# A change to a kernel

A Trainium2 kernel in raw Bass. Each change is traced through the code before it is run; then its result is given, and at the end why.

## The inputs

From the reference program:

~~~python
kernel_name = 'mk_decoder_preln_d2_seqx_r4_394c35'
~~~

The reference program's inputs, by name, type and shape:

~~~text
x: float32 [1, 2048, 256]
ctx_1024: float32 [1, 1601, 256]
L0_attn_w_attn: float32 [256, 768]
L0_attn_b_attn: float32 [768]
L0_attn_w_proj: float32 [256, 256]
L0_attn_b_proj: float32 [256]
L0_xattn_W_q: float32 [256, 256]
L0_xattn_b_q: float32 [256]
L0_xattn_W_k: float32 [256, 256]
L0_xattn_b_k: float32 [256]
L0_xattn_W_v: float32 [256, 256]
L0_xattn_b_v: float32 [256]
L0_xattn_W_o: float32 [256, 256]
L0_xattn_b_o: float32 [256]
L0_ffn_Wg: float32 [256, 8]
L0_ffn_bg: float32 [8]
L0_ffn_W1: float32 [8, 256, 1024]
L0_ffn_W2: float32 [8, 256, 1024]
L0_ffn_W3: float32 [8, 1024, 256]
L1_attn_W_qkv: float32 [256, 768]
L1_attn_b_qkv: float32 [768]
L1_attn_q_gamma: float32 [16]
L1_attn_q_beta: float32 [16]
L1_attn_k_gamma: float32 [16]
L1_attn_k_beta: float32 [16]
L1_attn_W_out: float32 [256, 256]
L1_attn_b_out: float32 [256]
L1_xattn_Wq: float32 [256, 256]
L1_xattn_bq: float32 [256]
L1_xattn_Wk: float32 [256, 256]
L1_xattn_bk: float32 [256]
L1_xattn_Wv: float32 [256, 256]
L1_xattn_bv: float32 [256]
L1_xattn_Wo: float32 [256, 256]
L1_xattn_bo: float32 [256]
L1_ffn_phi_w: float32 [2048, 256]
L1_ffn_phi_b: float32 [2048]
L1_ffn_expert_w: float32 [64, 256, 256]
L1_ffn_expert_b: float32 [64, 256]
~~~

## The kernel

This version passes the check below. Parts that the changes do not touch are left out, as marked.

~~~python
from contextlib import ExitStack
import concourse.bass as bass
from concourse import mybir
F32, BF16, I32, U32, U8 = (mybir.dt.float32, mybir.dt.bfloat16, mybir.dt.int32, mybir.dt.uint32,
                           mybir.dt.uint8)
ALU = mybir.AluOpType
ACT = mybir.ActivationFunctionType
X = mybir.AxisListType.X
P = 128
N = 2048
T = N // P
D = 256
DT = D // P
H = 16
HD = D // H
HALF_HEADS = P // HD
BANK = 512
# ... lines 18 to 24 left out
PARTS = 3
# ... lines 26 to 34 left out
        self.eng, self.sem, self.n = eng, sem, 0
# ... lines 36 to 39 left out
def wait(eng, sem, value):
    if not isinstance(value, int) or value > 0:
        eng.wait_ge(sem, value)
class Core:
    def __init__(self, nc, ctx):
        self.nc, self.ctx, self.n, self.sems = nc, ctx, 0, []
    def sb(self, ctx, name, shape, dt=F32):
        return ctx.enter_context(self.nc.sbuf_tensor(self.unique(name), shape, dt))
    def ps(self, ctx, name, shape, dt=F32):
        return ctx.enter_context(self.nc.psum_tensor(self.unique(name), shape, dt))
    def sem(self, name):
        self.sems.append(self.nc.alloc_semaphore(self.unique(name)))
        return self.sems[-1]
# ... lines 53 to 56 left out
    def dram(self, name, shape, dt=F32):
        return self.nc.dram_tensor(name, shape, dt, kind="Internal").ap()
# ... lines 59 to 77 left out
        def _(sp):
            sp.dma_start(c.x[:], x_in.rearrange("b (t p) d -> p (b t) d", p=P)).then_inc(x_loaded, 16)
            sp.wait_ge(x_loaded, 16)
# ... lines 81 to 125 left out
            def _(act):
                act.wait_ge(var_ready, T)
                nc.scalar.activation(root[:], mv[:, :, 1], ACT.Sqrt, bias=c.eps[:, 0:1]).then_inc(root_ready, 1)
def transpose_tiles(c, src, dst, tiles=T, rows=N, dt=F32, scale=None, bias=None):
# ... lines 130 to 132 left out
    with ExitStack() as s:
        slots = [c.ps(s, "tp", [P, BANK], dt) for _ in range(4)]
        turned, copied = c.sem("turned"), [c.sem("copied_dve"), c.sem("copied_act")]
        width = lambda g: min(4 * P, rows - 4 * P * g)
        with nc.Block() as block:
# ... lines 138 to 148 left out
            def copy(i, eng):
# ... lines 150 to 153 left out
                if bias is not None:
                    if i % 2:
                        ins = nc.scalar.activation(out, in_, ACT.Identity, scale=scale[:, h:h + 1],
                                                   bias=bias[:, h:h + 1])
# ... lines 158 to 168 left out
            def _(dve):
                for i in range(0, len(groups), 2):
                    copy(i, dve)
            @block.scalar
            def _(act):
                for i in range(1, len(groups), 2):
                    copy(i, act)
def norm_and_turn(c, src, dst, h):
    nc = c.nc
    groups = [(g, k) for g in range(T // 4) for k in range(DT)]
    with ExitStack() as s:
# ... lines 180 to 182 left out
        stats_done, var_ready, root_ready, rstd_ready, normed, turned, copied = (
# ... lines 184 to 199 left out
            def _(act):
                act.wait_ge(var_ready, T)
                nc.scalar.activation(root[:], mv[:, :, 1], ACT.Sqrt, bias=c.eps[:, 0:1]).then_inc(root_ready, 1)
                for i, (g, k) in enumerate(groups):
                    act.wait_ge(turned, i + 1)
                    nc.scalar.activation(dst[:, k, g * BANK:(g + 1) * BANK], slots[i % 4][:], ACT.Copy).then_inc(copied, 1)
                act.wait_ge(copied, len(groups))
# ... lines 207 to 221 left out
def quantize(c, src, dst, tiles, cols, group, rows_first=False, fold=1.0):
    nc = c.nc
    G, B = cols // group, cols // P
    with ExitStack() as s:
# ... lines 226 to 236 left out
        chain, cmax_ready, turned = c.sem("chain"), c.sem("cmax_ready"), c.sem("turned")
# ... lines 238 to 297 left out
    loaded = [c.sem("loaded_sp"), c.sem("loaded_act")]
# ... lines 299 to 306 left out
        def _(sp):
            send(sp, 0)
        @block.scalar
        def _(act):
            send(act, 1)
def row_of(vec, n):
    return vec.rearrange("(o n) -> o n", o=1).to_broadcast([P, n])
def project_tokens(c, lhs, rhs, bias, width, tiles, rows, dst, scale=None, residual=None):
    nc = c.nc
    spans = [(o, min(BANK, width - o)) for o in range(0, width, BANK)]
    with ExitStack() as s:
        slots = [c.ps(s, "prod", [P, len(spans) * BANK]) for _ in range(8 // len(spans) // 2)]
        K = len(slots)
        temp = c.sb(s, "temp", [P, 2, width])
        multiplied, added, chain = c.sem("multiplied"), c.sem("added"), c.sem("chain")
# ... lines 322 to 351 left out
def transposed_to_dram(c, srcs):
    nc = c.nc
    jobs = [(n, h, g) for n in range(len(srcs)) for h in range(DT) for g in range(T // 4)]
    per_half = T // 4
    with ExitStack() as s:
        slots = [c.ps(s, "tp", [P, 4 * P], BF16) for _ in range(4)]
        stage = c.sb(s, "stage", [P, len(srcs), DT, N], BF16)
        turned, copied, stored = c.sem("turned"), c.sem("copied"), c.sem("stored")
        with nc.Block() as block:
            @block.tensor
            def _(pe):
                for i, (n, h, g) in enumerate(jobs):
                    if i >= 4:
                        pe.wait_ge(copied, i - 3)
                    for t in range(4):
                        last = pe.transpose(slots[i % 4][:, t * P:(t + 1) * P],
                                            srcs[n][0][:, 4 * g + t, h * P:(h + 1) * P], c.identb[:])
                    last.then_inc(turned, 1)
            @block.vector
            def _(dve):
                for i, (n, h, g) in enumerate(jobs):
                    dve.wait_ge(turned, i + 1)
                    dve.tensor_copy(stage[:, n, h, g * BANK:(g + 1) * BANK], slots[i % 4][:]).then_inc(copied, 1)
            @block.sync
            def _(sp):
                for n, (_, op) in enumerate(srcs):
                    for h in range(DT):
                        sp.wait_ge(copied, (n * DT + h + 1) * per_half)
                        for e in range(HALF_HEADS):
                            sp.dma_start(op[0:HD, h * HALF_HEADS + e, :],
                                         stage[e * HD:(e + 1) * HD, n, h, :]).then_inc(stored, 16)
                sp.wait_ge(stored, 16 * len(srcs) * H)
def split_rows(c, values, rows):
    nc = c.nc
    W = H * T
    rows = [r.rearrange("h (t q) -> (h t) q", q=P) for r in rows]
    with ExitStack() as s:
# ... lines 389 to 392 left out
        chain, parted, turned, copied, stored = (c.sem("chain"), c.sem("parted"), c.sem("turned"),
                                                 c.sem("copied"), c.sem("stored"))
# ... lines 395 to 406 left out
            def _(pe):
                pe.wait_ge(parted, 1)
                for i in range(PARTS):
                    for b in range(W // P):
                        last = pe.transpose(turned_ps[:, i, b, :], part[:, i, b * P:(b + 1) * P], c.identb[:])
                last.then_inc(turned, 1)
            @block.sync
            def _(sp):
                sp.wait_ge(copied, 1)
                for i in range(PARTS):
                    sp.dma_start(rows[i].rearrange("(b r) q -> r b q", r=P), turned_sb[:, i, :, :]).then_inc(stored, 16)
                sp.wait_ge(stored, 16 * PARTS)
# ... lines 419 to 439 left out
        last = pe.matmul(ring[:, shift + a:shift + b], still[:, t * P:(t + 1) * P], moving[:, a:b],
                         start=True, stop=not has_diag)
# ... lines 442 to 454 left out
def causal_stats(c, operands, low, sums):
# ... lines 456 to 459 left out
    jobs = []
# ... lines 461 to 463 left out
    U = len(jobs)
    places, holders = ring_of_banks(jobs)
    START = -min(holders)
    with ExitStack() as s:
# ... lines 468 to 470 left out
        loaded = [c.sem("loaded0"), c.sem("loaded1")]
        scored, maxed, summed = c.sem("scored"), c.sem("maxed"), c.sem("summed")
# ... lines 473 to 477 left out
            def _(sp):
                load_head_pairs(sp, (q_sb, k_sb), operands, R1, loaded, scored, U)
# ... lines 480 to 489 left out
            def _(dve):
                with dve.Fori(0, H // 2) as g:
                    for par in range(2):
                        for u, job in enumerate(jobs):
                            dve.wait_ge(scored, g * (2 * U) + (par * U + u + 1))
                            dve.tensor_reduce(low[:, column(g, par, job)], ring[:, places[u] + job[1]:places[u] + job[2]],
                                              X, ALU.max, negate=True).then_inc(maxed, 1)
# ... lines 497 to 506 left out
def causal_maxima(c, operands, rows, by_key, out):
# ... lines 508 to 510 left out
    jobs = by_size[3] + [job for pair in zip(by_size[2], by_size[0]) for job in pair] + by_size[1]
    places, holders = ring_of_banks(jobs)
    START = -min(holders)
    with ExitStack() as s:
# ... lines 515 to 517 left out
        loaded = [c.sem("loaded0"), c.sem("loaded1")]
        scored, maxed = c.sem("scored"), c.sem("maxed")
        with nc.Block() as block:
            @block.sync
            def _(sp):
                load_head_pairs(sp, (q_sb, k_sb), operands, rows, loaded, scored, T)
# ... lines 524 to 543 left out
def causal_weights(c, operands, values32, out_rows):
# ... lines 545 to 553 left out
    U, LAG, S, W = len(units), 2, 3, 6
# ... lines 555 to 557 left out
        (_, lo, hi), (_, lo2, hi2) = unit
# ... lines 559 to 563 left out
        _, lo, hi, at = segment
# ... lines 565 to 567 left out
    with ExitStack() as s:
# ... lines 569 to 576 left out
        loaded = [c.sem("loaded0"), c.sem("loaded1")]
        scored, exped, clipped, used = c.sem("scored"), c.sem("exped"), c.sem("clipped"), c.sem("used")
        staged, stored = c.sem("staged"), [c.sem("stored0"), c.sem("stored1")]
# ... lines 580 to 687 left out
def layer0_attention(c, w_attn, b_attn, w_proj, b_proj, upto=None):
# ... lines 689 to 693 left out
    with ExitStack() as s:
# ... lines 695 to 697 left out
        with ExitStack() as s1:
            wq = c.sb(s1, "wq", [P, DT, 3 * D], BF16)
            hT = c.sb(s1, "hT", [P, DT, N], BF16)
# ... lines 701 to 726 left out
        HT = H * T
# ... lines 728 to 730 left out
        top = c.sb(s, "top", [P, HT])
# ... lines 732 to 741 left out
                def _(dve):
                    run(dve, "dve")
                @block.scalar
                def _(act):
                    run(act, "act")
                @block.gpsimd
                def _(pool):
                    run(pool, "pool")
# ... lines 750 to 784 left out
def rows_to_dram(c, values, out):
    nc = c.nc
    W = H * T
    with ExitStack() as s:
        ps = c.ps(s, "turned", [P, W // P, P])
        sb = c.sb(s, "turned", [P, W // P, P])
        turned, copied, stored = c.sem("turned"), c.sem("copied"), c.sem("stored")
        with nc.Block() as block:
            @block.tensor
            def _(pe):
                for b in range(W // P):
                    last = pe.transpose(ps[:, b, :], values[:, b * P:(b + 1) * P], c.identf[:])
                last.then_inc(turned, 1)
            @block.vector
            def _(dve):
                dve.wait_ge(turned, 1)
                dve.tensor_copy(sb[:], ps[:]).then_inc(copied, 1)
            @block.sync
            def _(sp):
                sp.wait_ge(copied, 1)
                sp.dma_start(out.rearrange("h (t q) -> (h t) q", q=P).rearrange("(b r) q -> r b q", r=P),
                             sb[:]).then_inc(stored, 16)
                sp.wait_ge(stored, 16)
# ... lines 808 to 821 left out
            def _(dve):
                line = Line(dve, chain)
                line(dve.tensor_tensor(oT[:], oT[:], by_query[:], ALU.mult))
                line(dve.tensor_reduce(col[:], oT[:], X, ALU.max, apply_absolute_value=True))
                ceil_pow2(line, dve, col[:], cl[:], cs[:])
                line(dve.reciprocal(ci[:], col[:]))
# ... lines 828 to 842 left out
        project_tokens(c, oqT, wp, bias, D, T, N, c.x, scale=row, residual=c.x)
# ... lines 844 to 850 left out
def transpose_tiles_back(c, src, dst, scale):
    nc = c.nc
    with ExitStack() as s:
        slots = [c.ps(s, "tp", [P, 2 * D]) for _ in range(4)]
        scaled, turned, copied = c.sem("scaled"), c.sem("turned"), c.sem("copied")
        with nc.Block() as block:
            @block.scalar
            def _(act):
                for h in range(DT):
                    nc.scalar.activation(src[:, h, :], src[:, h, :], ACT.Copy, scale=scale[:, h:h + 1]).then_inc(scaled, 1)
# ... lines 861 to 872 left out
            def _(dve):
                for i in range(T // 2):
                    dve.wait_ge(turned, i + 1)
                    dve.tensor_copy(dst[:, 2 * i:2 * i + 2, :],
                                    slots[i % 4][:].rearrange("p (t d) -> p t d", t=2)).then_inc(copied, 1)
def project_features(c, lhs, rhs, bias, cols, dst, scale=1.0):
    nc = c.nc
    jobs = [(h, o, min(BANK, cols - o)) for h in range(DT) for o in range(0, cols, BANK)]
    with ExitStack() as s:
# ... lines 882 to 884 left out
        added = [c.sem("added_dve"), c.sem("added_act")]
        with nc.Block() as block:
# ... lines 887 to 905 left out
            def _(act):
                act.wait_ge(bias_ready, 1)
                for i in range(1, len(jobs), 2):
                    h, o, w = jobs[i]
                    act.wait_ge(multiplied, i + 1)
                    nc.scalar.activation(dst[:, h, o:o + w], slots[i % 4][:, 0:w], ACT.Identity,
                                         bias=scaled[:, h:h + 1], scale=scale).then_inc(added[1], 1)
# ... lines 913 to 915 left out
    jobs = [(h, o, min(step, cols - o)) for h in range(DT) for o in range(0, cols, step)]
# ... lines 917 to 921 left out
        high, middle, rested, low, stored = (c.sem("high"), c.sem("middle"), c.sem("rested"), c.sem("low"),
                                             c.sem("stored"))
        with nc.Block() as block:
            @block.scalar
            def _(act):
                for i, (h, o, w) in enumerate(jobs):
                    nc.scalar.activation(part[:, i, order[0], 0:w], src[:, h, o:o + w], ACT.Copy).then_inc(high, 1)
# ... lines 929 to 939 left out
            def _(pool):
                for i, (h, o, w) in enumerate(jobs):
                    pool.wait_ge(middle, i + 1)
                    pool.tensor_tensor(part[:, i, order[2], 0:w], rest[:, i % 2, 0:w], part[:, i, order[1], 0:w],
                                       ALU.subtract).then_inc(low, 1)
            @block.sync
            def _(sp):
                for i, (h, o, w) in enumerate(jobs):
                    sp.wait_ge(low, i + 1)
                    sp.dma_start(rows[h, :, :, o:o + w].rearrange("a p n -> p a n"),
                                 part[:, i, :, 0:w]).then_inc(stored, 16)
                sp.wait_ge(stored, 16 * J)
# ... lines 952 to 970 left out
        def _(dve):
            for dst, src in pairs:
                dve.tensor_copy(dst[:, :, :].rearrange("p t (e h) -> p t h e", e=HD),
                                src[:, :, :].rearrange("p t (h e) -> p t h e", e=HD)).then_inc(ordered, 1)
            dve.wait_ge(ordered, len(pairs))
# ... lines 976 to 978 left out
def cross_attention(c, q_parts, k_parts, values, out_rows):
# ... lines 980 to 988 left out
    with ExitStack() as s:
# ... lines 990 to 999 left out
        turned = [c.sb(s, "turned", [P, PARTS, 32], BF16) for _ in range(3)]
        stage = [c.sb(s, "stage", [P, BANK]) for _ in range(3)]
        loaded, shift_stored, shift_loaded, stored = ([c.sem(f"{n}{i}") for i in range(3)] for n in
                                                      ("loaded", "shift_stored", "shift_loaded", "stored"))
        a_scored, a_maxed, scored, exped, used = (c.sem(n) for n in ("a_scored", "a_maxed", "scored", "exped", "used"))
# ... lines 1005 to 1170 left out
def attention_output(c, sums, w, bias):
    nc = c.nc
    inverse_rows = c.dram(c.unique("inverse_rows"), [H, N])
    with ExitStack() as s:
# ... lines 1175 to 1177 left out
        totals_loaded, inverted, stored, weighted = (c.sem(n) for n in ("totals_loaded", "inverted", "stored", "weighted"))
# ... lines 1179 to 1190 left out
            def _(act):
                for h, (dst, src) in enumerate(sums_by_head(sums, oT)):
                    act.dma_start(dst, src).then_inc(sums_loaded[h // HALF_HEADS], 16)
# ... lines 1194 to 1202 left out
        project_tokens(c, oT, w, bias, D, T, N, c.x, residual=c.x)
# ... lines 1204 to 1208 left out
        def _(dve):
            dve.memset(out[:, :, :, HD:2 * HD], 1.0).then_inc(filled, 1)
            dve.tensor_copy(out[:, :, :, 0:HD], v[:].rearrange("p t (h e) -> p h t e", e=HD)).then_inc(placed, 1)
            dve.wait_ge(filled, 1)
            dve.wait_ge(placed, 1)
# ... lines 1214 to 1218 left out
        def _(pool):
            pool.memset(buf, 0.0).then_inc(zeroed, 1)
            pool.wait_ge(zeroed, 1)
def by_feature(dst, v):
    return [(dst[:, h:h + 1], v.rearrange("(h p o) -> h p o", p=P, o=1)[h]) for h in range(DT)]
def cross_layer(c, name, ctx_in, ws, bs, transposed):
# ... lines 1225 to 1228 left out
    with ExitStack() as s:
# ... lines 1230 to 1233 left out
        jobs = list(fills) + [(bv[:], row_of(bs[2], D)), (bo[:], row_of(bs[3], D))]
# ... lines 1235 to 1261 left out
        with ExitStack() as s1:
            hT = c.sb(s1, "hT", [P, DT, N])
# ... lines 1264 to 1276 left out
def route(c, gates, scatter_at, gather_at, weight):
    nc = c.nc
    with ExitStack() as s:
# ... lines 1280 to 1286 left out
        before = c.sb(s, "before", [P, T, E])
# ... lines 1288 to 1294 left out
        gap_ready, ratio_ready, topped = c.sem("gap_ready"), c.sem("ratio_ready"), c.sem("topped")
# ... lines 1296 to 1298 left out
            def _(pool):
                pool.iota(number_i[:], pattern=[[1, E]], base=0, channel_multiplier=0).then_inc(numbered, 1)
                pool.iota(token_i[:], pattern=[[P, T]], base=0, channel_multiplier=1).then_inc(numbered, 1)
            @block.tensor
            def _(pe):
                pe.wait_ge(labelled, 1)
                pe.matmul(counts[:], c.triu[:], label[:], start=True, stop=True)
                pe.matmul(totals[:], c.onesb[:], label[:], start=True, stop=True).then_inc(counted, 1)
            @block.scalar
            def _(act):
                act.wait_ge(gap_ready, 1)
                nc.scalar.activation(ratio[:], gap[:], ACT.Exp).then_inc(ratio_ready, 1)
# ... lines 1311 to 1354 left out
        def _(pool):
            for scatter, a, rows, b in jobs:
                at = bass.IndirectOffsetOnAxis(ap=rows, axis=0)
                pool.indirect_dma_start(out=a, out_offset=at if scatter else None, in_=b,
                                        in_offset=None if scatter else at).then_inc(moved, 16)
            pool.wait_ge(moved, 16 * len(jobs))
# ... lines 1361 to 1364 left out
def experts(c, slots_in, buffers, weights, loaded, slots_out):
# ... lines 1366 to 1369 left out
    with ExitStack() as s:
# ... lines 1371 to 1377 left out
        turn_ps = [c.ps(s, "turn", [P, BANK]) for _ in range(2)]
# ... lines 1379 to 1381 left out
        stored = [c.sem("stored0"), c.sem("stored1")]
        turned, placed, multiplied, tanhed, gated, joined, summed, copied = (
            c.sem(n) for n in ("turned", "placed", "multiplied", "tanhed", "gated", "joined", "summed", "copied"))
# ... lines 1385 to 1393 left out
        with nc.Block() as block:
# ... lines 1395 to 1422 left out
            def _(pe):
                def turn(g, par):
# ... lines 1425 to 1451 left out
                def step(g, par):
                    widen(g, par)
                    if not (isinstance(g, int) and g * 2 + par == E - 1):
                        turn(g + par, 1 - par)
                    narrow(g, par)
                turn(0, 0)
                pairs(pe, step)
            @block.scalar
            def _(act):
                def step(g, par):
                    e = g * 2 + par
                    for m in range(MH):
                        act.wait_ge(multiplied, e * MH + (m + 1))
                        wait(act, gated, e * MH + (m - 1))
                        nc.scalar.activation(tanh[m % 2][:], a_ps[m % 2][:, 0:CAP], ACT.Tanh, scale=0.5)\
                            .then_inc(tanhed, 1)
                    for i, n in enumerate(sizes):
                        act.wait_ge(summed, e * ST + (i + 1))
                        if i == 0:
                            wait(act, stored[par], g * (16 * (1 + (part > 0))))
                        nc.scalar.activation(out_sb[par][0:n, i, :], out_ps[(par * ST + i) % 2][0:n, 0:D], ACT.Copy)\
                            .then_inc(copied, 1)
                pairs(act, step)
            @block.vector
            def _(dve):
                def place(g, par):
                    e = g * 2 + par
                    for h in range(DT):
                        dve.wait_ge(turned, e * DT + (h + 1))
                        dve.tensor_copy(rowsT[par][:, h, :], turn_ps[h % 2][:, 0:CAP]).then_inc(placed, 1)
                def step(g, par):
                    e = g * 2 + par
                    for m in range(MH):
                        dve.wait_ge(tanhed, e * MH + (m + 1))
                        wait(dve, joined, e * MH + (m - 1))
                        dve.scalar_tensor_tensor(gate[m % 2][:], tanh[m % 2][:], 1.0, a_ps[m % 2][:, 0:CAP],
                                                 ALU.add, ALU.mult).then_inc(gated, 1)
                        dve.wait_ge(gated, e * MH + (m + 1))
                        if m == 0:
                            wait(dve, summed, (e - 1) * ST)
# ... lines 1492 to 1497 left out
def expert_layer(c, wg, bg, w1, w2, w3):
    nc = c.nc
    slots_in = c.dram("slots_in", [E * CAP + 2 * N, D])
    slots_out = c.dram("slots_out", [E * CAP + 1, D])
    with ExitStack() as s:
# ... lines 1503 to 1508 left out
        with ExitStack() as s1:
            h = c.sb(s1, "h", [P, T, D])
            hT = c.sb(s1, "hT", [P, DT, N])
# ... lines 1512 to 1520 left out
                def _(sp):
                    for e in range(2):
                        expert_weights(sp, buffers, (w1, w2, w3), e, e, expert_loaded)
            norm_and_turn(c, c.x, hT, h)
            project_tokens(c, hT, wg_sb, bg_sb, E, T, N, gates)
# ... lines 1526 to 1528 left out
        with ExitStack() as s1:
            y = [c.sb(s1, "y", [P, T, D]) for _ in range(2)]
            gathered, added = [c.sem("gathered0"), c.sem("gathered1")], c.sem("added")
            with nc.Block() as block:
                @block.gpsimd
                def _(pool):
                    for k in range(2):
                        for t in range(T):
                            at = bass.IndirectOffsetOnAxis(ap=gather_at[k][:, t:t + 1], axis=0)
                            pool.indirect_dma_start(out=y[k][:, t, :], out_offset=None, in_=slots_out,
                                                    in_offset=at).then_inc(gathered[k], 16)
                @block.vector
                def _(dve):
                    for k in range(2):
                        dve.wait_ge(gathered[k], 16 * T)
                        for t in range(T):
                            if k:
                                dve.wait_ge(added, t + 1)
                            dve.scalar_tensor_tensor(c.x[:, t, :], y[k][:, t, :], weight[k][:, t:t + 1], c.x[:, t, :],
                                                     ALU.mult, ALU.add).then_inc(added, 1)
WIN = 2 * P
def window_maxima(c, q_parts, k_parts, shift):
    nc = c.nc
    GT = N // WIN
    G = T // GT
    with ExitStack() as s:
        q_sb = [c.sb(s, "q_sb", [SR, N], BF16) for _ in range(2)]
        k_sb = [c.sb(s, "k_sb", [SR, N], BF16) for _ in range(2)]
        slots = [c.ps(s, "score", [P, GT, WIN]) for _ in range(2)]
        loaded = [c.sem("loaded0"), c.sem("loaded1")]
        scored, maxed = c.sem("scored"), c.sem("maxed")
        with nc.Block() as block:
            @block.sync
            def _(sp):
                def loads(head, par, products):
                    wait(sp, scored, products)
# ... lines 1565 to 1571 left out
            def _(pe):
                with pe.Fori(0, H // 2) as g:
                    for par in range(2):
                        pe.wait_ge(loaded[par], (g + 1) * (16 * PAIR_LOADS))
                        for i in range(G):
# ... lines 1577 to 1587 left out
                            last.then_inc(scored, 1)
            @block.vector
            def _(dve):
                dve.sem_inc(maxed, 2)
                with dve.Fori(0, H // 2) as g:
                    for par in range(2):
                        for i in range(G):
                            n = par * G + i
                            dve.wait_ge(scored, g * (2 * G) + (n + 1))
                            dve.tensor_reduce(shift[:, bass.ds(g * (2 * T) + n * GT, GT)], slots[n % 2][:], X, ALU.max,
                                              negate=True).then_inc(maxed, 1)
def window_weights(c, q_parts, k_parts, shift_rows, values, out_rows):
    nc = c.nc
    KT = 4
    U, LAG, S = T // KT, 2, 2
    HEAD_PAIRS = H // 2
    LOADS = PAIR_LOADS + 2
    with ExitStack() as s:
# ... lines 1606 to 1608 left out
        slots = [c.ps(s, "score", [P, KT, WIN]) for _ in range(S)]
        sums = [c.ps(s, "sums", [P, BANK]) for _ in range(2)]
        probs = [c.sb(s, "probs", [P, KT, WIN]) for _ in range(S)]
        stage = [c.sb(s, "stage", [P, BANK]) for _ in range(2)]
        loaded = [c.sem("loaded0"), c.sem("loaded1")]
        stored = [c.sem("stored0"), c.sem("stored1")]
        scored, exped, used, staged, ones_set = (c.sem(n) for n in ("scored", "exped", "used", "staged", "ones_set"))
# ... lines 1616 to 1620 left out
        with nc.Block() as block:
            @block.sync
            def _(sp):
                def loads(head, par, products):
                    wait(sp, used, products)
# ... lines 1626 to 1646 left out
            def _(pe):
                def score(g, i):
# ... lines 1649 to 1651 left out
                    wait(pe, exped, g * (2 * U) + (i - S + 1))
# ... lines 1653 to 1658 left out
                    last.then_inc(scored, 1)
                def add_up(g, i):
                    par, u, slot = i // U, i % U, i % S
                    pe.wait_ge(exped, g * (2 * U) + (i + 1))
                    if u == 0:
                        wait(pe, staged, g * 2 + (par - 1))
# ... lines 1665 to 1673 left out
                    last.then_inc(used, 1)
# ... lines 1675 to 1684 left out
            def _(act):
                def pair(g, last):
                    for i in range(2 * U):
                        u, slot = i % U, i % S
                        act.wait_ge(scored, g * (2 * U) + (i + 1))
                        wait(act, used, g * (2 * U) + (i - S + 1))
                        end = KT * WIN - (P if u == U - 1 else 0)
                        flat = lambda a: a[:].rearrange("p k w -> p (k w)")[:, 0:end]
                        nc.scalar.activation(flat(probs[slot]), flat(slots[slot]), ACT.Exp).then_inc(exped, 1)
                pairs(act, pair)
            @block.vector
            def _(dve):
                def pair(g, last):
                    for par in range(2):
                        dve.wait_ge(used, g * (2 * U) + U * (par + 1))
                        wait(dve, stored[par], g * 16)
                        dve.tensor_copy(stage[par][:], sums[par][:]).then_inc(staged, 1)
                pairs(dve, pair)
def head_norm(c, a, out, gamma, beta, fold):
    nc = c.nc
    HT = H * T
    with ExitStack() as s:
# ... lines 1707 to 1710 left out
        over = lambda x: x[:, :, None].to_broadcast([P, HT, HD])
        with nc.Block() as block:
            @block.vector
            def _(dve):
                line = Line(dve, chain)
                line(dve.tensor_reduce(mean[:], by_head(a), X, ALU.add))
                line(dve.tensor_scalar(mean[:], mean[:], -1.0 / HD, None, ALU.mult))
                dve.tensor_tensor(by_head(a), by_head(a), over(mean), ALU.add).then_inc(centred, 1)
# ... lines 1719 to 1721 left out
                line(dve.tensor_reduce(var[:], by_head(square), X, ALU.add))
# ... lines 1723 to 1730 left out
            def _(act):
                act.wait_ge(centred, 1)
                nc.scalar.activation(square[:], a[:, :, :], ACT.Square).then_inc(squared, 1)
                act.wait_ge(var_ready, 1)
                nc.scalar.activation(root[:], var[:], ACT.Sqrt, bias=c.eps[:, 0:1]).then_inc(root_ready, 1)
def window_layer(c, w_qkv, b_qkv, q_gamma, q_beta, k_gamma, k_beta, w_out, b_out):
    nc = c.nc
    q_parts = c.dram("w_q_parts", [PARTS * HD, H, N], BF16)
    k_parts = c.dram("w_k_parts", [PARTS * HD, H, N], BF16)
    shift_rows = c.dram("w_shift_rows", [PARTS, H, N], BF16)
    sums = c.dram("w_sums", [H, P, BANK])
    with ExitStack() as s:
        wo, bo = c.sb(s, "wo", [P, DT, D]), c.sb(s, "bo", [P, D])
        values = c.sb(s, "values", [P, H, T, 32])
        with ExitStack() as s1:
# ... lines 1746 to 1752 left out
            with ExitStack() as s2:
                hT = c.sb(s2, "hT", [P, DT, N])
                v = c.sb(s2, "v", [P, T, D])
                norm_and_turn(c, c.x, hT, v)
                for i, dst in enumerate((*qk, v)):
                    project_tokens(c, hT, w[:, :, i * D:(i + 1) * D], b[:, i * D:(i + 1) * D], D, T, N, dst)
                values_with_ones(c, v, values, T)
            for i, parts in enumerate((q_parts, k_parts)):
                with ExitStack() as s2:
                    gamma, beta = affine[2 * i:2 * i + 2]
                    normed = c.sb(s2, "normed", [P, T, D])
                    head_norm(c, qk[i], normed, gamma, beta, (HD ** -0.5, 1.0)[i])
                    turned = c.sb(s2, "turned", [P, DT, N])
                    transpose_tiles(c, normed, turned, scale=gamma, bias=beta)
                    split_to_dram(c, turned, N, parts, (Q_ORDER, K_ORDER)[i])
        shift = c.sb(s, "shift", [P, H * T])
        window_maxima(c, q_parts, k_parts, shift)
        split_rows(c, shift[:], [shift_rows[i] for i in range(PARTS)])
        window_weights(c, q_parts, k_parts, shift_rows, values, sums)
        attention_output(c, sums, wo, bo)
NE = 64
NP = 32
SL = NE * NP
SLT = SL // P
SPT = P // NP
LOW_CLIP, HIGH_CLIP = -33000.0, 65000.0
def bias_rows(c, v, rows):
    nc = c.nc
    parts = c.dram("bias_parts", [PARTS, SL], BF16)
    with ExitStack() as s:
        a = c.sb(s, "a", [SLT, P])
        part = c.sb(s, "part", [SLT, PARTS, P], BF16)
        rest = c.sb(s, "rest", [SLT, 2, P])
        loaded, chain, stored = c.sem("loaded"), c.sem("chain"), c.sem("stored")
        with nc.Block() as block:
            @block.sync
            def _(sp):
                sp.dma_start(a[:], v.rearrange("(t q) -> t q", q=P)).then_inc(loaded, 16)
                sp.wait_ge(chain, 5)
                sp.dma_start(parts.rearrange("a (t q) -> t a q", q=P), part[:]).then_inc(stored, 16)
                sp.wait_ge(stored, 16)
                sp.dma_start(rows[:], parts).then_inc(loaded, 16)
                sp.wait_ge(loaded, 32)
            @block.vector
            def _(dve):
                line = Line(dve, chain)
                dve.wait_ge(loaded, 16)
                line(dve.tensor_copy(part[:, 0, :], a[:]))
                line(dve.tensor_tensor(rest[:, 0, :], a[:], part[:, 0, :], ALU.subtract))
                line(dve.tensor_copy(part[:, 1, :], rest[:, 0, :]))
                line(dve.tensor_tensor(rest[:, 1, :], rest[:, 0, :], part[:, 1, :], ALU.subtract))
                line(dve.tensor_copy(part[:, 2, :], rest[:, 1, :]))
def logits(c, pe, out, hT, phiT, bias, t, first_col, cols):
    for o in range(0, cols, BANK):
        pe.matmul(out[:, o:o + BANK], c.onesb[0:PARTS, :], bias[:, first_col + o:first_col + o + BANK],
                  start=True, stop=False)
        for k in range(DT):
# ... lines 1810 to 1816 stand in the diff
    jobs = [(half, t) for half in range(2) for t in range(T)]
    ht = SLT // 2
    S, LAG = 4, 2
    with ExitStack() as s:
        lg = [c.ps(s, "logit", [P, W]) for _ in range(2)]
# ... lines 1822 to 1827 stand in the diff
        over = lambda a: a[:, :, None].to_broadcast([P, G, NP])
        with nc.Block() as block:
            @block.tensor
            def _(pe):
                def mix(i):
                    half, t = jobs[i]
                    pe.wait_ge(weighed, i + 1)
                    if t == 0 and half:
                        pe.wait_ge(out, 1)
                    for b in range(ht):
                        last = pe.matmul(acc[:, b, :], e[i % S][:, b * P:(b + 1) * P], h[:, t, :],
                                         start=(t == 0 and b % 2 == 0), stop=(t == T - 1), skip_group_check=True)
# ... lines 1840 to 1845 stand in the diff
                for i in range(len(jobs) - LAG, len(jobs)):
                    mix(i)
            @block.vector
            def _(dve):
                def shift(i):
                    b = i % S
                    dve.wait_ge(scored, i + 1)
                    dve.tensor_reduce(top[b][:], by(lg[i % 2]), X, ALU.max).then_inc(topped, 1)
                    dve.wait_ge(topped, i + 1)
                    wait(dve, used, i - S + 1)
                    dve.tensor_tensor(by(e[b]), by(lg[i % 2]), over(top[b]), ALU.subtract).then_inc(shifted, 1)
                def total_of(i):
                    b = i % S
                    dve.wait_ge(exped, i + 1)
                    dve.tensor_reduce(total[b][:], by(e[b]), X, ALU.add).then_inc(summed, 1)
                    dve.wait_ge(summed, i + 1)
                    dve.reciprocal(inverse[b][:], total[b][:]).then_inc(inverted, 1)
                def clip(half):
                    dve.wait_ge(used, (half + 1) * T)
                    dve.tensor_scalar(mixed[:, half * ht:(half + 1) * ht, :], acc[:], LOW_CLIP, HIGH_CLIP,
                                      ALU.max, ALU.min).then_inc(out, 1)
                for i in range(len(jobs)):
                    if i == T + LAG:
                        clip(0)
                    shift(i)
                    if i:
                        total_of(i - 1)
                total_of(len(jobs) - 1)
                clip(1)
# ... lines 1875 to 1882 stand in the diff
                    pool.wait_ge(inverted, i + 1)
                    pool.tensor_tensor(by(e[i % S]), by(e[i % S]), over(inverse[i % S]), ALU.mult).then_inc(weighed, 1)
def soft_experts(c, slotsT, w, bias, results):
    nc = c.nc
    B = 6
    with ExitStack() as s:
        w_sb = [c.sb(s, "w", [P, SPT * DT, D]) for _ in range(B)]
        pick = c.sb(s, "pick", [SPT, P])
        slots = [c.ps(s, "out", [P, D]) for _ in range(4)]
        loaded = [c.sem("loaded") for _ in range(B)]
        ones_set, picked, multiplied, copied = (c.sem(n) for n in ("ones_set", "picked", "multiplied", "copied"))
        with nc.Block() as block:
            @block.sync
            def _(sp):
                for i in range(SLT):
                    wait(sp, multiplied, i - B + 1)
                    sp.dma_start(w_sb[i % B][:], w[i * SPT:(i + 1) * SPT].rearrange("e (k p) n -> p (e k) n", p=P))\
                        .then_inc(loaded[i % B], 16)
# ... lines 1901 to 1910 left out
            def _(pe):
                pe.wait_ge(picked, 2)
                for i in range(SLT):
                    wait(pe, copied, i - 3)
                    pe.wait_ge(loaded[i % B], (i // B + 1) * 16)
                    pe.matmul(slots[i % 4][:], pick[:], bias[:, i, :], start=True, stop=False, skip_group_check=True)
                    for k in range(DT):
                        for j in range(SPT):
                            a = i * P + j * NP
                            last = pe.matmul(slots[i % 4][j * NP:(j + 1) * NP, :], slotsT[:, k, a:a + NP],
                                             w_sb[i % B][:, j * DT + k, :], start=False, stop=(k == DT - 1),
                                             skip_group_check=True)
                    last.then_inc(multiplied, 1)
            @block.vector
            def _(dve):
# ... lines 1926 to 1958 stand in the diff
                    pe.wait_ge(copied, (t + 1) * TG)
                    wait(pe, added, t - 1)
                    for st in range(SLT):
                        last = pe.matmul(y[t % 2][:, 0:D], eT[t % 2][:, st, :], results[:, st, :],
# ... lines 1963 to 1983 stand in the diff
                    dve.wait_ge(summed, t + 1)
                    dve.reciprocal(inverse[t % 2][:], total[t % 2][:]).then_inc(inverted, 1)
                def add(t):
                    dve.wait_ge(used, t + 1)
                    dve.tensor_tensor(c.x[:, t, :], y[t % 2][:, 0:D], c.x[:, t, :], ALU.add).then_inc(added, 1)
# ... lines 1989 to 1996 stand in the diff
                def copy(t):
                    wait(act, used, t - 1)
# ... lines 1999 to 2005 stand in the diff
                    act.wait_ge(shifted, t + 1)
                    nc.scalar.activation(e[t % 2][:], e[t % 2][:], ACT.Exp).then_inc(exped, 1)
                copy(T - 1)
            @block.gpsimd
            def _(pool):
                for t in range(T):
                    pool.wait_ge(inverted, t + 1)
                    pool.tensor_tensor(by(e[t % 2]), by(e[t % 2]), over(inverse[t % 2]), ALU.mult).then_inc(weighed, 1)
# ... lines 2014 to 2034 stand in the diff
            with nc.Block() as block:
                @block.scalar
                def _(act):
                    nc.scalar.activation(mixed[:], mixed[:], ACT.Tanh).then_inc(squashed, 1)
# ... lines 2039 to 2045 stand in the diff
    with nc.Block() as block:
        @block.sync
        def _(sp):
            sp.dma_start(out.rearrange("b (t p) d -> p (b t) d", p=P), c.x[:]).then_inc(stored, 16)
            sp.wait_ge(stored, 16)
def decoder(nc, a, out):
    with ExitStack() as ctx:
        c = Core(nc, ctx)
        setup(c, a["x"])
        layer0_attention(c, *(a[f"L0_attn_{n}"] for n in ("w_attn", "b_attn", "w_proj", "b_proj")))
        c.recycle()
        cross_layer(c, "c0", a["ctx_1024"], [a[f"L0_xattn_W_{n}"] for n in "qkvo"],
                    [a[f"L0_xattn_b_{n}"] for n in "qkvo"], False)
        c.recycle()
        expert_layer(c, *(a[f"L0_ffn_{n}"] for n in ("Wg", "bg", "W1", "W2", "W3")))
# ... lines 2061 to 2069 left out
def kernel(**inputs):
# ... lines 2071 to 2081 left out
    return run_bass_kernel_spmd(nc, [arrays], core_ids=[0]).results[0]["out_x"]
~~~

## The check

Each version is built for the chip and then run in the instruction-level simulator with its race detector on. The run must end, and the outputs must be finite and agree with the reference within bounds. A version can fail by a data race, a semaphore race, a deadlock, NaN or inf, wrong values, a read of memory that it has not written, or a refusal by the build. The simulator fills memory that was never written with NaN and refuses most reads of bytes that still belong to an earlier tile.

## Change 1, to the kernel above

~~~diff
--- before.py
+++ after.py
@@ -1810,7 +1810,7 @@
             last = pe.matmul(out[:, o:o + BANK], hT[:, k, t * P:(t + 1) * P],
                              phiT[:, k, first_col + o:first_col + o + BANK], start=False, stop=(k == DT - 1))
     return last
-def dispatch(c, h, hT, phiT, bias, mixed):
+def dispatch(c, h, hT, phiT, bias, mixed, logit_rows):
     nc = c.nc
     W = SL // 2
     G = W // NP
@@ -1822,6 +1822,8 @@
         acc = c.ps(s, "acc", [P, ht, D])
         e = [c.sb(s, "e", [P, W]) for _ in range(S)]
         top, total, inverse = ([c.sb(s, n, [P, G]) for _ in range(S)] for n in ("top", "total", "inverse"))
+        kept = [c.sb(s, "kept", [P, W]) for _ in range(2)]
+        copied, stored = c.sem("copied"), [c.sem("stored0"), c.sem("stored1")]
         scored, topped, shifted, exped, summed, inverted, weighed, used, out = (
             c.sem(n) for n in ("scored", "topped", "shifted", "exped", "summed", "inverted", "weighed", "used", "out"))
         by = lambda a: a[:].rearrange("p (g e) -> p g e", e=NP)
@@ -1840,6 +1842,7 @@
                     last.then_inc(used, 1)
                 for i, (half, t) in enumerate(jobs):
                     wait(pe, shifted, i - 1)
+                    wait(pe, copied, i - 1)
                     logits(c, pe, lg[i % 2], hT, phiT, bias, t, half * W, W).then_inc(scored, 1)
                     if i >= LAG:
                         mix(i - LAG)
@@ -1875,8 +1878,19 @@
             @block.scalar
             def _(act):
                 for i in range(len(jobs)):
+                    act.wait_ge(scored, i + 1)
+                    wait(act, stored[i % 2], i // 2 * 16)
+                    nc.scalar.activation(kept[i % 2][:], lg[i % 2][:], ACT.Copy).then_inc(copied, 1)
                     act.wait_ge(shifted, i + 1)
                     nc.scalar.activation(e[i % S][:], e[i % S][:], ACT.Exp).then_inc(exped, 1)
+            @block.sync
+            def _(sp):
+                for i, (half, t) in enumerate(jobs):
+                    sp.wait_ge(copied, i + 1)
+                    sp.dma_start(logit_rows[t * P:(t + 1) * P, half * W:(half + 1) * W], kept[i % 2][:])\
+                        .then_inc(stored[i % 2], 16)
+                for k in range(2):
+                    sp.wait_ge(stored[k], 16 * len(jobs) // 2)
             @block.gpsimd
             def _(pool):
                 for i in range(len(jobs)):
@@ -1926,33 +1940,40 @@
                 for i in range(SLT):
                     dve.wait_ge(multiplied, i + 1)
                     dve.tensor_copy(results[:, i, :], slots[i % 4][:]).then_inc(copied, 1)
-def combine(c, hT, phiT, bias, results):
-    nc = c.nc
-    with ExitStack() as s:
-        lg = c.ps(s, "logit", [P, SL])
-        turn = [c.ps(s, "turn", [P, BANK]) for _ in range(2)]
+def combine(c, logit_rows, results):
+    B, TS = 3, 4
+    nc = c.nc
+    with ExitStack() as s:
+        lg = [c.sb(s, "logit", [P, SL]) for _ in range(B)]
+        turn = [c.ps(s, "turn", [P, BANK]) for _ in range(TS)]
         y = [c.ps(s, "y", [P, BANK]) for _ in range(2)]
         e = [c.sb(s, "e", [P, SL]) for _ in range(2)]
         eT = [c.sb(s, "eT", [P, SLT, P]) for _ in range(2)]
         top, total, inverse = ([c.sb(s, n, [P, NP]) for _ in range(2)] for n in ("top", "total", "inverse"))
-        scored, topped, shifted, exped, summed, inverted, weighed, turned, copied, used, added = (
-            c.sem(n) for n in ("scored", "topped", "shifted", "exped", "summed", "inverted", "weighed", "turned", "copied", "used",
+        loaded = [c.sem(f"loaded{k}") for k in range(B)]
+        topped, shifted, exped, summed, inverted, weighed, turned, copied, used, added = (
+            c.sem(n) for n in ("topped", "shifted", "exped", "summed", "inverted", "weighed", "turned", "copied", "used",
                                "added"))
         by_number = lambda a: a[:].rearrange("p (n q) -> p q n", q=NP)
         by = lambda a: a[:].rearrange("p (n q) -> p n q", q=NP)
         over = lambda a: a[:, None, :].to_broadcast([P, NE, NP])
         TG = SLT // 4
         with nc.Block() as block:
+            @block.sync
+            def _(sp):
+                for t in range(T):
+                    wait(sp, shifted, t - B + 1)
+                    sp.dma_start(lg[t % B][:], logit_rows[t * P:(t + 1) * P, :]).then_inc(loaded[t % B], 16)
             @block.tensor
             def _(pe):
                 def turn_over(t):
                     pe.wait_ge(weighed, t + 1)
                     for g in range(TG):
                         n = t * TG + g
-                        wait(pe, copied, n - 1)
+                        wait(pe, copied, n - TS + 1)
                         for b in range(4):
                             st = 4 * g + b
-                            last = pe.transpose(turn[n % 2][:, b * P:(b + 1) * P], e[t % 2][:, st * P:(st + 1) * P],
+                            last = pe.transpose(turn[n % TS][:, b * P:(b + 1) * P], e[t % 2][:, st * P:(st + 1) * P],
                                                 c.identf[:])
                         last.then_inc(turned, 1)
                 def sum_up(t):
@@ -1963,21 +1984,18 @@
                                          start=(st == 0), stop=(st == SLT - 1))
                     last.then_inc(used, 1)
                 for t in range(T):
-                    wait(pe, shifted, t)
-                    logits(c, pe, lg, hT, phiT, bias, t, 0, SL).then_inc(scored, 1)
+                    turn_over(t)
                     if t:
-                        turn_over(t - 1)
                         sum_up(t - 1)
-                turn_over(T - 1)
                 sum_up(T - 1)
             @block.vector
             def _(dve):
                 def shift(t):
-                    dve.wait_ge(scored, t + 1)
-                    dve.tensor_reduce(top[t % 2][:], by_number(lg), X, ALU.max).then_inc(topped, 1)
+                    dve.wait_ge(loaded[t % B], (t // B + 1) * 16)
+                    dve.tensor_reduce(top[t % 2][:], by_number(lg[t % B]), X, ALU.max).then_inc(topped, 1)
                     dve.wait_ge(topped, t + 1)
                     wait(dve, turned, (t - 1) * TG)
-                    dve.tensor_tensor(by(e[t % 2]), by(lg), over(top[t % 2]), ALU.subtract).then_inc(shifted, 1)
+                    dve.tensor_tensor(by(e[t % 2]), by(lg[t % B]), over(top[t % 2]), ALU.subtract).then_inc(shifted, 1)
                 def total_of(t):
                     dve.wait_ge(exped, t + 1)
                     dve.tensor_reduce(total[t % 2][:], by_number(e[t % 2]), X, ALU.add).then_inc(summed, 1)
@@ -1989,8 +2007,9 @@
                 for t in range(T):
                     shift(t)
                     total_of(t)
-                    if t:
-                        add(t - 1)
+                    if t > 1:
+                        add(t - 2)
+                add(T - 2)
                 add(T - 1)
             @block.scalar
             def _(act):
@@ -1999,7 +2018,7 @@
                     for g in range(TG):
                         act.wait_ge(turned, t * TG + g + 1)
                         out = eT[t % 2][:, 4 * g:4 * g + 4, :].rearrange("p a b -> p (a b)")
-                        nc.scalar.activation(out, turn[g % 2][:], ACT.Copy).then_inc(copied, 1)
+                        nc.scalar.activation(out, turn[(t * TG + g) % TS][:], ACT.Copy).then_inc(copied, 1)
                 for t in range(T):
                     if t:
                         copy(t - 1)
@@ -2014,21 +2033,22 @@
 def soft_layer(c, phi_w, phi_b, expert_w, expert_b):
     nc = c.nc
     with ExitStack() as s:
-        hT = c.sb(s, "hT", [P, DT, N])
-        phiT = c.sb(s, "phiT", [P, DT, SL])
-        bias = c.sb(s, "bias", [PARTS, SL], BF16)
+        logit_rows = c.dram("logit_rows", [N, SL])
         expert_bias = c.sb(s, "expert_bias", [SPT, SLT, D])
         results = c.sb(s, "results", [P, SLT, D])
         with ExitStack() as s1:
             mixed = c.sb(s1, "mixed", [P, SLT, D])
             with ExitStack() as s2:
+                hT = c.sb(s2, "hT", [P, DT, N])
+                phiT = c.sb(s2, "phiT", [P, DT, SL])
+                bias = c.sb(s2, "bias", [PARTS, SL], BF16)
                 h, phi = c.sb(s2, "h", [P, T, D]), c.sb(s2, "phi", [P, SLT, D])
                 load(c, [(phi[:], phi_w.rearrange("(t p) d -> p t d", p=P)),
                          (expert_bias[:], expert_b.rearrange("(t j) d -> j t d", j=SPT))])
                 bias_rows(c, phi_b, bias)
                 transpose_tiles(c, phi, phiT)
                 norm_and_turn(c, c.x, hT, h)
-                dispatch(c, h, hT, phiT, bias, mixed)
+                dispatch(c, h, hT, phiT, bias, mixed, logit_rows)
             slotsT = c.sb(s1, "slotsT", [P, DT, SL])
             layernorm(c, mixed, mixed)
             squashed = c.sem("squashed")
@@ -2039,7 +2059,7 @@
                     act.wait_ge(squashed, 1)
             transpose_tiles(c, mixed, slotsT)
             soft_experts(c, slotsT, expert_w, expert_bias, results)
-        combine(c, hT, phiT, bias, results)
+        combine(c, logit_rows, results)
 def store_x(c, out):
     nc = c.nc
     stored = c.sem("stored")
~~~

### Trace

1. Hunks in order.
- `dispatch` gains `logit_rows`.
- It also gains two `kept` SBUF tiles [P, 1024] and the semaphores `copied`, `stored0` and `stored1`.
- PE adds `wait(pe, copied, i - 1)` before `logits`.
- ACT adds a copy of `lg[i % 2]` to `kept[i % 2]`, and a new SP block stores it.
- `combine` drops its logits matmuls. `lg` becomes three SBUF tiles [P, 2048], `turn` has four banks, and `scored` is replaced by `loaded[k]`.
- A new SP block in `combine` loads the rows, and the `turn` indices become `% TS`.
- The PE loop drops `wait(pe, shifted, t)` and turns t before summing t - 1.
- DVE delays `add` by one more trip.
- `soft_layer` makes a DRAM tensor [2048, 2048] and moves `hT`, `phiT` and `bias` into `s2`.

2. Space. During `dispatch` these 16 KiB items live per partition: `c.x`, `expert_bias`, `results`, `mixed`, `hT`, `phiT`, `h`, `phi` and the four `e` tiles, which makes 144 KiB. `bias` adds 4, `kept` 8 and the statistics 1.5, so about 157.5 KiB plus small constants. The Trainium skill's SBUF page gives about 208 KiB usable. In `combine`, `lg` takes 24, `e` 16, `eT` 16, and `c.x`, `expert_bias` and `results` 48, about 104 KiB. PSUM in `dispatch` is 2 x 2 banks for `lg` and 4 for `acc`, which is 8. In `combine` it is 4 + 2 = 6. Space holds.

3. Does a `kept` slot get overwritten before its store ends? ACT waits `stored[i % 2]` for `i // 2 * 16`. At i=0 and 1 there is no wait. At i=2 it needs stored0 >= 16, the store of job 0. At i=17 it needs stored1 >= 128, meaning eight odd jobs 1..15. At i=31 it needs 240, meaning fifteen stores. Only one store per semaphore is in flight, because the next copy of that parity waits for the previous store. The counts are therefore unambiguous.

4. Does SP finish? `16 * len(jobs) // 2` = 16 x 32 // 2 = 256, and each parity has 16 stores of 16. All logits have landed before the block ends. Rows `t * P` and columns `half * W` cover [2048, 2048] exactly once.

5. Can PE overwrite `lg` under the new copy? Job 2 writes `lg[0]` after shifted >= 1 and copied >= 1, which is the copy of job 0. Job 31 waits for 30, covering job 29. `wait(pe, copied, i - 1)` closes the write after read.

6. ACT and DVE both read `lg[i % 2]`. ACT has `act.wait_ge(scored, i + 1)`, then the copy. DVE has `dve.wait_ge(scored, i + 1)`, then `tensor_reduce`, then the subtraction. Nothing orders the copy against these two reads. At i=0 both engines start on the same two banks as soon as scored reaches 1. No bytes are written by either into PSUM, so this is no read-write hazard. The Trainium skill's PSUM page, however, counts reads against reads by two engines in one bank and quadrant as a collision on silicon. Whether the simulator's detector flags a pair of reads is not shown by any printed line. This suspicion stays open.

7. Can `dispatch` deadlock? ACT runs copy 0, exp 0, copy 1, exp 1. Copy i needs scored i+1, and exp i needs shifted i+1. PE at i=2 needs shifted 1 and copied 1, neither of which depends on logits 2. At the half change, DVE `clip(0)` before shift(18) waits used >= 16, which mix(15) gives after logits(17). That one needs shifted 16 and copied 16, both earlier. Mix(16) then needs `out` from that clip. SP waits on copies and, at the end, on its own stores. No cycle appears.

8. `combine` loads. SP at t=0..2 has no wait. At t=3 it needs shifted >= 1, so `lg[0]` is free. At t=15 it needs 13, the shift of 12. Both DVE reads of a slot lie before that increment, as topped is awaited before the subtraction. DVE waits `(t // B + 1) * 16`: t=3 needs loaded0 >= 32, and t=15 needs 96 from six loads 0, 3, 6, 9, 12, 15. One load per semaphore is in flight. The DRAM rows were written under the same handle in `dispatch`, whose SP awaited them.

9. `turn` slots. TG=4, so group n uses `turn[n % 4]`, and ACT uses `(t * TG + g) % TS`, the same. Group 4 waits copied >= 1 and group 63 waits 60; each covers group n - 4. In `eT`, `wait(act, used, t - 1)` at t=2 needs sum_up(0), and sum_up(t) waits copied `(t + 1) * TG`.

10. Does the new PE order deadlock? PE runs turn 0, turn 1, sum 0, turn 2, sum 1. Turn 1 needs weighed 2, hence exp(1). ACT reaches exp(1) after copy(0), which needs turned 4 from turn 0. DVE shift(2) needs turned >= 4, and total_of(2) needs exp(2), which follows copy(1) and needs turned 8 from turn 1. Then add(0) needs used 1, which sum 0 gives after copied 4. Trip 3: copy(2) needs turned 12 and used >= 1, and turn 2 follows sum 0. Sum 2 needs added >= 1, which trip 2 gave. Sum 3 follows turn 4 and needs added >= 2, which trip 3 gave. Last: trip 15 does add(13), then add(14) and add(15); sum 15 needs added >= 14. Every wait is met by earlier work.

11. Reuse of `e`, `inverse` and `y`. Shift(t) waits turned `(t - 1) * TG`, so turn_over(t - 2) has read `e[t % 2]`. That also implies Pool finished with `inverse[t % 2]`. `y[t % 2]` is guarded by `wait(pe, added, t - 1)`. The removed wait on shifted protected only the PSUM logits, which no longer exist.

12. Lifetimes and names. After `s2` closes, `hT`, `phiT` and `bias` have no reader, as `combine` no longer takes them. `slotsT` is filled by `transpose_tiles` before `soft_experts`. `"logit_rows"` is a fixed DRAM name like `"bias_parts"`, which the same layer also makes once per call. Operands are legal: ACT Copy reads fp32 PSUM into SBUF, and the DMAs touch only SBUF and DRAM.

13. Values. The copy keeps fp32 logits, and the matmul sequence per bank is the same as the one removed, so the outputs should match.

14. Weighing: all counts close, and no cycle or stale read is found. The riskiest new access is the ACT read of `lg[i % 2]` beside DVE's reads. PE's overwrite is closed by `wait(pe, copied, i - 1)`, but the pair of reads is unordered. If the detector treats shared bank reads as a conflict, the version fails there with B. Since no byte is written in that pair, a pass is the likelier forecast.

Verdict before the run: it passes the check (chance of passing: 62 in 100).

### Result

The version failed with a data race.

~~~text
PsumBankConflict: PSUM bank conflict (core 0): Activation READ(logit_1031) and the earlier DVE READ(logit_1031) both use PSUM bank 0, partitions 0-31, and nothing orders them: the earlier instruction is DVE instruction #4758 and engine Activation is only synchronized with DVE instructions through #4757.
Prior Instruction I-29863 : DVE TensorReduce wait:S[scored_1055]>=1 out=[dt.float32@top_1038_set:[[32, 128], [1, 32]]] in=[dt.float32@logit_1031_set:[[1024, 128], [32, 32], [1, 32]]] op=AluOpType.max axis=AxisListType.X  update:S[topped_1056]++1
Current Instruction I-30153 : ACT Activation wait:S[scored_1055]>=1 out=[dt.float32@kept_1050_set:[[1024, 128], [1, 1024]]] in=[dt.float32@logit_1031_set:[[1024, 128], [1, 1024]], 0, 1, 0] func=ActivationFunctionType.Copy  update:S[copied_1052]++1
~~~

## Trying a fix

Step 6 found it: the message's Activation READ of logit_1031 into kept_1050 and DVE TensorReduce #4758 (ACT synchronized through #4757) both wait only for scored_1055. The copy can follow shift(i)'s reduction and subtraction; shifted >= i + 1 orders both, whereas topped covers only the reduction.

~~~diff
--- before.py
+++ after.py
@@ -1879,8 +1879,7 @@
             def _(act):
                 for i in range(len(jobs)):
-                    act.wait_ge(scored, i + 1)
+                    act.wait_ge(shifted, i + 1)
                     wait(act, stored[i % 2], i // 2 * 16)
                     nc.scalar.activation(kept[i % 2][:], lg[i % 2][:], ACT.Copy).then_inc(copied, 1)
-                    act.wait_ge(shifted, i + 1)
                     nc.scalar.activation(e[i % S][:], e[i % S][:], ACT.Exp).then_inc(exped, 1)
             @block.sync
~~~

Shifted >= i + 1 follows both DVE reads of lg[i % 2]. DVE returns to those banks only after scored >= i + 3, and PE issues that product after copied >= i + 1. Shift(i) needs no copy of job i, so no cycle arises, the clip at i = 18 included. Space is unchanged. The remaining risk is a fault in combine, which the first failure hid; its printed counts close. Chance of passing: 88 in 100.

The patched version passed the check.

The pass confirms that waiting for `shifted` before the copy removes the conflict, and that no second fault shows in this check; the patched version was not run on a chip. The patch cures the fault and keeps the change whole. It gives up the overlap of job i's copy with DVE's two reads of the same logits, and Exp i still queues behind that copy. PE's `wait(pe, shifted, i - 1)` is now implied by its wait on `copied`.

## Why change 1 failed

The deciding rule is in the Trainium skill's PSUM page, and the message applies it: two engines may not be in one bank and 32-partition quadrant at once, reads against reads included.

Before the change ACT never touched `lg`. Its Exp works in place on `e`, in SBUF, so only PE and DVE used those banks, ordered by `scored` and `shifted`.

A run of the failing version on the chip would be at risk too: that page measured ScalarE reads against VectorE reads raising the collision error, with colliding readers mostly getting wrong data.

The trace in hindsight. Step 6 reached the very pair and cited the skill's rule on reads against reads. Just before the rule it had written "No bytes are written by either into PSUM, so this is no read-write hazard", which is true but is not what the rule tests, and it left the suspicion open over how the detector treats reads. Step 14 set the rule aside on that same ground, "Since no byte is written in that pair", and turned the doubt into a pass. The check's text does not name a PSUM bank conflict, so the detector's answer was not printed, but the rest pointed to a failure: the skill page includes reads against reads, and both engines wait for the same `scored` value.

Step 13's "the outputs should match" assumed clean reads of `lg`; under a collision the page says they mostly are not. Step 5 is right about PE but covers only the writer.

The sums in step 2 and the counts in steps 3, 4 and 7 to 11 hold on recounting.

To carry over. When a change gives a second engine a read of a PSUM tile, look for a wait that orders it against every access by another engine to the same bank and quadrant, reads included; two waits on the same producer semaphore order neither reader against the other, and two reads at the same time already collide.
